# A change to a kernel

A Trainium2 kernel in raw Bass. Each change is traced through the code before it is run; then its result is given, and at the end why.

## The inputs

From the reference program:

~~~python
kernel_name = 'mk_flamingo_gated_d2_seqx_r4_68ba2a'
~~~

The reference program's inputs, by name, type and shape:

~~~text
x: float32 [8, 100, 256]
ctx_1024: float32 [8, 361, 256]
mask_BxSxS2_bk1: bool [8, 100, 361]
g_xattn: float32 [2]
g_ffn: float32 [2]
L0_xattn_Wq: float32 [256, 256]
L0_xattn_bq: float32 [256]
L0_xattn_Wk: float32 [256, 256]
L0_xattn_bk: float32 [256]
L0_xattn_Wv: float32 [256, 256]
L0_xattn_bv: float32 [256]
L0_ffn_w_router: float32 [16, 256]
L0_ffn_gate_up_proj: float32 [16, 256, 1024]
L0_ffn_down_proj: float32 [16, 512, 256]
L0_ffn_w_gate: float32 [512, 256]
L0_ffn_w_up: float32 [512, 256]
L0_ffn_w_down: float32 [256, 512]
L1_xattn_wq: float32 [256, 256]
L1_xattn_wk: float32 [256, 256]
L1_xattn_wv: float32 [256, 256]
L1_xattn_wo: float32 [256, 256]
L1_xattn_bo: float32 [256]
L1_ffn_Wq: float32 [256, 256]
L1_ffn_Wk_c: float32 [256, 64]
L1_ffn_Wv_c: float32 [256, 64]
L1_ffn_Wk: float32 [64, 256]
L1_ffn_Wv: float32 [64, 256]
L1_ffn_Wo: float32 [256, 256]
L1_ffn_W_shared_in: float32 [256, 1024]
L1_ffn_W_shared_out: float32 [512, 256]
L1_ffn_W1_shared: float32 [256, 1024]
L1_ffn_W2_experts: float32 [8, 512, 256]
L1_ffn_Wg_gate: float32 [256, 2]
L1_ffn_We_gate: float32 [256, 8]
L1_ffn_group_bias: float32 [2]
L1_ffn_expert_bias: float32 [8]
L1_ffn_norm1_w: float32 [256]
L1_ffn_norm2_w: float32 [256]
~~~

## The kernel

This version passes the check below. Parts that the changes do not touch are left out, as marked.

~~~python
import numpy as np
import concourse.bass as bass
from concourse import mybir
from contextlib import ExitStack
NB, T, D = 8, 100, 256
CTX = 361
KT = D // 128
KEYS = 121
NJ = 3
CPAD = KEYS * NJ
CEV = CTX + 1
NT = NB * T
HALF = NT // 2
NH, DH = 16, 16
NG = NH // 4
F = 512
FT = F // 128
NE, CAP = 16, 64
NPAIR = NE // 2
NSLOT = NE * CAP
FULL = CAP
SKIP = 1 << 20
NX, EPG = 8, 4
DC = 64
LN_EPS, RMS_EPS = 1e-5, 1e-6
NEG = -1000000000.0
RING = 3
LAST_IN_CTX = max(i for i in range(NPAIR) if i % RING == RING - 1)
SB = [0, 1, 7]
SBC = [0, 1, 7, 5]
KV_AT = [1, 3, 11, 13, 15]
ACT_COPIES = 1
HALVES = [slice(0, NG // 2 * T), slice(NG // 2 * T, NG * T)]
SWAP_PAIRS = [i ^ 1 for i in range(32)]
UPPER_HALF = [16 + i % 16 for i in range(32)]
CONSTS = dict(ident=128, headmask=8, lower=T, cos=T, sin=T, rev16=NE, base16=NE, rev8=NX)
def const_slices():
    at, out = 0, {}
    for name, width in CONSTS.items():
        out[name] = slice(at, at + width)
        at += width
    return out, at
def build(nc, A, out):
    f32, f32r, i32, u8 = mybir.dt.float32, mybir.dt.float32r, mybir.dt.int32, mybir.dt.uint8
    ALU, ACT, AX = mybir.AluOpType, mybir.ActivationFunctionType, mybir.AxisListType
    ctx = ExitStack()
    with ctx:
        def sb(name, shape, dt=f32):
            return ctx.enter_context(nc.sbuf_tensor(name, shape, dt))
        def sem(name):
            return ctx.enter_context(nc.semaphore(name))
        cs, ncols = const_slices()
        consts = sb("consts", [128, ncols])
        ident = consts[:, cs["ident"]]
        ones = sb("ones", [128, CPAD])
        zero_rows = sb("zero_rows", [128, D])
        minus_half = sb("minus_half", [T, NB])
        gates = sb("gates", [128, 4])
        tg = sb("tg", [128, 4])
        x = sb("x", [T, NB, D])
        hN = sb("hN", [T, NB, D])
        hT = sb("hT", [128, KT, NT])
        bn6 = sb("bn6", [T, NB, 6])
        mv = sb("mv", [T, NB, 2])
        std = sb("std", [T, NB])
        rstd = sb("rstd", [T, NB])
        GU = KT * 2 * F
        EW = GU + FT * D
        ctxbuf = sb("ctxbuf", [128, 2 * EW])
        ctxT = ctxbuf[:, 0:KT * NB * CPAD].rearrange("p (k b c) -> p k b c", k=KT, b=NB)
        brow = {n: sb("row_" + n, [T, D]) for n in ("bv", "bo", "n1", "n2")}
        grow = sb("grow", [T, D])
        big = sb("big", [128, NB * NJ * D + 256])
        ctxN = big[:, 0:NB * NJ * D].rearrange("p (b j d) -> p b j d", b=NB, j=NJ)
        arena = sb("arena", [128, 6656 + 320])
        def carve(start, *dims, rows=128):
            n = int(np.prod(dims))
            names = "abcd"[:len(dims)]
            part = arena[0:rows, start:start + n]
            if len(dims) == 1:
                return part
            return part.rearrange(f"p ({' '.join(names)}) -> p {' '.join(names)}",
                                  **dict(zip(names[:-1], dims[:-1])))
        W = KT * D
        wq0 = carve(0, KT, D)
        wk0 = carve(W, KT, D)
        wv0 = carve(2 * W, KT, D)
        fold = carve(3 * W, KT, D)
        keep = carve(4 * W, 2, CTX, rows=T)
        drop = carve(4 * W + 2 * CTX, 2, CTX, rows=T)
        sc = carve(4 * W + 4 * CTX, 2, CTX, rows=T)
        bqk = sb("bqk", [128, 2, KT])
        foldv = sb("foldv", [128, 4])
        fold0 = sb("fold0", [1, 1])
        tT = sb("tT", [128, KT, NT])
        sil = sb("sil", [128, 2, F])
        row_T = sil[:].rearrange("p a b -> p (a b)")
        cT = row_T[0:1, 0:NT]
        ccol = sb("ccol", [T, NB])
        mask8 = sb("mask8", [T, NB, CTX], u8)
        NP_ = 4
        prob = sb("prob", [T, NP_, CPAD])
        nmx = sb("nmx", [T, 4, NB])
        rsum = sb("rsum", [T, NB])
        rg = sb("rg", [T, NB])
        pT = carve(4 * W + 6 * CTX, 2, NJ * T)
# ... lines 107 to 133 left out
        krT = kflat.rearrange("p (k t) -> p k t", k=KT)
        vpad = carve(0, 2, NJ, NH * 32)
        qbd = carve(2 * NJ * NH * 32, 2, KT, 8 * T)
        den = big[:, 1600:1600 + NG * T]
        attT = big[:, 2000:2000 + 2 * NG * T].rearrange("p (u g t) -> p u g t", u=2, g=NG)
# ... lines 139 to 144 left out
        wge = wflat[:, 3 * W:3 * W + KT * (2 + NX)].rearrange("p (k n) -> p k n", k=KT)
        avsb = big[:, 5200:5200 + 2 * NG * T].rearrange("p (u g t) -> p u g t", u=2, g=NG)
        kvcT = big[:, 3600:3600 + NT]
        rot = big[:, 4400:4400 + KT * NT]
# ... lines 149 to 155 left out
        with nc.sbuf_tensor("ring", [128, RING - 1, 2, EW], f32) as ring:
# ... lines 157 to 162 left out
        def part(start, *dims):
            names = "abcd"[:len(dims)]
            return split[:, start:start + int(np.prod(dims))].rearrange(
                f"p ({' '.join(names)}) -> p {' '.join(names)}", **dict(zip(names[:-1], dims[:-1])))
        NHP = NH // 2
# ... lines 168 to 172 left out
        PB = [ctx.enter_context(nc.psum_tensor(f"pb{i}", [128, 512], f32)) for i in range(8)]
        def bank3(i, a, n, rows=128):
            return PB[i][0:rows, 0:a * n].rearrange("p (a n) -> p a n", a=a)
        S = {}
        def s(name):
            if name not in S:
                S[name] = sem(name)
            return S[name]
# ... lines 181 to 203 left out
        def _(sp):
# ... lines 205 to 236 left out
            def load_pair(i):
                for e in range(2):
                    sp.dma_start(pairs[i % RING][:, e, 0:GU].rearrange("p (k n) -> p k n", k=KT),
                                 A["L0_ffn_gate_up_proj"][2 * i + e].rearrange("(k p) n -> p k n", p=128)) \
                        .then_inc(s(f"ld_ring{i % RING}"), 16)
                    sp.dma_start(pairs[i % RING][:, e, GU:].rearrange("p (k n) -> p k n", k=FT),
                                 A["L0_ffn_down_proj"][2 * i + e].rearrange("(k p) n -> p k n", p=128)) \
                        .then_inc(s(f"ld_ring{i % RING}"), 16)
# ... lines 245 to 285 left out
            def store_k(b):
                sp.wait_ge(s("c_kl"), b + 1)
                for hl in range(2):
                    sp.dma_start(kx_dram[b, hl].rearrange("(k p) c -> p k c", p=128), kx[:, hl].bitcast(f32)).then_inc(s("c_kst"), 16)
            def load_k(b):
                sp.wait_ge(s("c_kst"), 32 * (b + 1))
                if b >= 2:
                    sp.wait_ge(s("c_s"), NH * (b - 1))
                for odd in range(2):
                    for r in range(4):
                        at = 64 * odd + DH * r
                        sp.dma_start(k4[b % 2][at:at + DH].bitcast(f32),
                                     kx_dram[b, r % 2].rearrange("(h o d) c -> o d h c", o=2, d=DH)[odd]) \
                            .then_inc(s(f"c_k4_{b % 2}"), 16)
            def store_q(half):
                sp.wait_ge(s("c_ql"), half + 1)
                for hl in range(2):
                    sp.dma_start(qx_dram[hl, :, HALF * half:HALF * (half + 1)].rearrange("(k p) c -> p k c", p=128),
                                 qx[:, hl, :, HALF * half:HALF * (half + 1)].bitcast(f32)).then_inc(s("c_qst"), 16)
            def load_q(two):
                if two >= 2:
                    sp.wait_ge(s("c_s"), 2 * NH * (two - 1))
                for odd in range(2):
                    for r in range(4):
                        at = 64 * odd + DH * r
                        sp.dma_start(q4[at:at + DH, two % 2].bitcast(f32),
                                     qx_dram[r // 2, :, 2 * T * two:2 * T * (two + 1)]
                                     .rearrange("(h o d) c -> o d h c", o=2, d=DH)[odd]).then_inc(s(f"c_q4_{two % 2}"), 16)
# ... lines 314 to 323 left out
            for b in range(2, NB):
                store_k(b)
                load_k(b)
                if b >= 4 and b % 2 == 0:
                    load_q(b // 2)
            sp.wait_ge(s("c_s"), NB * NH)
            for i, n in enumerate(("L1_ffn_W_shared_in", "L1_ffn_W1_shared")):
                sp.dma_start(wgu2[:, i], A[n].rearrange("(k p) n -> p k n", p=128)).then_inc(s("ld_we"), 16)
# ... lines 332 to 347 left out
            def inverse_root(st, a=0, z=NB, part=0):
                pool.wait_ge(s("n_var"), turn(st) + part + 1)
                nc.gpsimd.tensor_tensor(rstd[:, a:z], std[:, a:z], minus_half[:, a:z], ALU.pow) \
                    .then_inc(s("n_std"), 1)
# ... lines 352 to 383 left out
            def spread_queries(b, done):
                q = qT[:, :, T * b:T * b + T].unsqueeze(2).to_broadcast([128, KT, 8, T])
                m = consts[:, cs["headmask"]].unsqueeze(1).unsqueeze(3).to_broadcast([128, KT, 8, T])
                nc.gpsimd.tensor_tensor(qbd[:, b % 2].rearrange("p k (h t) -> p k h t", h=8), q, m, ALU.mult) \
                    .then_inc(done, 1)
            def low_part(dst, whole, high, done):
                nc.gpsimd.tensor_tensor(dst, whole, high.bitcast(f32), ALU.subtract).then_inc(done, 1)
            def k_low(b):
                pool.wait_ge(s("c_kh"), b + 1)
                low_part(kx[:, 1], kraw[:, b % 2, :, 0:CEV], kx[:, 0], s("c_kl"))
# ... lines 394 to 416 left out
        def _(act):
            def ln_act(st):
                for g in range(NB // 2):
                    act.wait_ge(s("n_tp"), NB // 2 * turn(st) + g + 1)
                    nc.scalar.activation(hT[:, :, 2 * T * g:2 * T * (g + 1)], bank3(g % 2, KT, 2 * T), ACT.Copy) \
                        .then_inc(s("n_hT"), 1)
# ... lines 423 to 477 left out
            def xg_copy(i):
                act.wait_ge(s("b_xt"), i + 1)
                if i >= 2:
                    act.wait_ge(s("b_gu"), i - 1)
                nc.scalar.activation(xgT[:, i % 2], bank3(6, KT, 128), ACT.Copy).then_inc(s("b_xtsb"), 1)
            xg_copy(0)
            for i in range(NPAIR + 1):
                if i < NPAIR:
                    act.wait_ge(s("b_gu"), i + 1)
                    act.wait_ge(s("b_hid"), 2 * FT)
                    if i >= 2:
                        act.wait_ge(s("b_au"), i - 1)
                    nc.scalar.activation(sil[:, i % 2, :], PB[2 * (i % 2)][:, :], ACT.Silu).then_inc(s("b_esil"), 1)
                if i + 1 < NPAIR:
                    xg_copy(i + 1)
                if i >= 1:
                    p = i - 1
                    act.wait_ge(s("b_y"), p + 1)
                    if p >= 2:
                        act.wait_ge(s(f"b_yst{p % 2}"), 16 * (p // 2))
                    nc.scalar.activation(yb[:, p % 2, :], PB[5][:, 0:D], ACT.Copy).then_inc(s("b_ysb"), 1)
            act.wait_ge(s("o_flag"), 1)
            over = act.value_load(flag[0:1, 0:1], min_val=0, max_val=NT)
            with act.If(over > 0):
                with act.Fori(0, NE) as e:
                    for b in range(NB):
                        act.wait_ge(s("o_gu"), NB * e + (b + 1))
                        nc.scalar.activation(sil[0:T, 0, :], PB[0][0:T, :], ACT.Silu, scale=ocol[:, b:b + 1]) \
                            .then_inc(s("o_sil"), 1)
            def q_copy(st):
                for u in range(2 * KT):
                    half, n = u // KT, u % KT
                    cut = slice(HALF * half, HALF * (half + 1))
                    act.wait_ge(s(st + "_q"), u + 1)
                    nc.scalar.activation(qT[:, n, cut], PB[4 + u % 2][:, 0:HALF], ACT.Copy,
                                         scale=float(DH) ** -0.5).then_inc(s(st + "_qsb"), 1)
                    if st == "c" and n == KT - 1:
                        act.wait_ge(s("c_qsb"), u + 1)
                        nc.scalar.activation(qx[:, 0, :, cut], qT[:, :, cut], ACT.Copy).then_inc(s("c_qh"), 1)
            def kv_copy(b, i):
                act.wait_ge(s("c_pr"), 5 * b + i + 1)
                if i < KT:
                    if b >= 2:
                        act.wait_ge(s("c_kl"), b - 1)
                    nc.scalar.activation(kraw[:, b % 2, i, :], PB[6][:, 0:CPAD], ACT.Copy).then_inc(s("c_prsb"), 1)
                else:
                    nc.scalar.activation(vpad[0:KEYS, b % 2, i - KT, :].rearrange("p (h c) -> p h c", c=32)[:, :, 0:DH],
                                         PB[6][0:KEYS, 0:D].rearrange("p (h c) -> p h c", c=DH), ACT.Copy) \
                        .then_inc(s("c_prsb"), 1)
            def k_high(b):
                act.wait_ge(s("c_prsb"), 5 * b + KT)
                if b >= 1:
                    act.wait_ge(s("c_kst"), 32 * b)
                nc.scalar.activation(kx[:, 0], kraw[:, b % 2, :, 0:CEV], ACT.Copy).then_inc(s("c_kh"), 1)
            for b in range(2):
                for i in range(5):
                    kv_copy(b, i)
                    if b == 0 and i == KT - 1:
                        k_high(0)
            ln_act("c")
            q_copy("c")
            k_high(1)
            def sums_copy(quad):
                act.wait_ge(s("c_av"), quad + 1)
                if quad >= 8:
                    act.wait_ge(s("c_att"), quad // NG - 1)
                nc.scalar.activation(avsb[:, quad // NG % 2, quad % NG, :], PB[4][:, 0:T], ACT.Copy) \
                    .then_inc(s("c_avsb"), 1)
            for n in range(NB * NH):
                b, h = n // NH, n % NH
                act.wait_ge(s("c_max"), n + 1)
                if n >= 4:
                    act.wait_ge(s("c_pt"), n - 3)
                nc.scalar.activation(prob[:, n % 4, 0:CTX], PB[SBC[n % 4]][0:T, 0:CTX], ACT.Exp,
                                     bias=nmx[:, n % 4, 0:1]).then_inc(s("c_p"), 1)
                if n >= 2 and (n - 2) % 4 == ACT_COPIES:
                    m = n - 2
                    act.wait_ge(s("c_pt"), m + 1)
                    if m >= 8:
                        act.wait_ge(s("c_av"), m // 4 - 1)
                    nc.scalar.activation(pTq[0:KEYS, m % 8, :], PB[2 + m % 2][0:KEYS, 0:NJ * T], ACT.Copy) \
                        .then_inc(s("c_pta"), 1)
                if n % 4 == 0 and n >= 8:
                    sums_copy(n // 4 - 2)
                if 1 <= b < NB - 1 and h in KV_AT:
                    kv_copy(b + 1, KV_AT.index(h))
                    if h == KV_AT[KT - 1]:
                        k_high(b + 1)
            for quad in range(NB * NG - 2, NB * NG):
                sums_copy(quad)
            ln_act("d")
            q_copy("d")
            for half in range(2):
                act.wait_ge(s("d_kvc"), half + 1)
                nc.scalar.activation(kvcT[:, HALF * half:HALF * (half + 1)], PB[6 + half][:, 0:HALF], ACT.Copy) \
                    .then_inc(s("d_kvcsb"), 1)
            for u in range(2 * KT):
                n, half = u // 2, u % 2
                act.wait_ge(s("d_k"), u + 1)
                nc.scalar.activation(krT[:, n, HALF * half:HALF * (half + 1)], PB[4 + u % 2][:, 0:HALF], ACT.Copy) \
                    .then_inc(s("d_ksb"), 1)
            def v_copy(b):
                act.wait_ge(s("d_v"), b + 1)
                nc.scalar.activation(vpad[0:T, b % 2, 0, :].rearrange("p (h c) -> p h c", c=32)[:, :, 0:DH],
                                     PB[6][0:T, 0:D].rearrange("p (h c) -> p h c", c=DH), ACT.Copy).then_inc(s("d_vsb"), 1)
            def d_probs_copy(m):
                act.wait_ge(s("d_pt"), m + 1)
                if m >= 2:
                    act.wait_ge(s("d_av"), m - 1)
                nc.scalar.activation(pT4[0:T, m % 2, :], PB[2 + m % 2][0:T, 0:4 * T], ACT.Copy).then_inc(s("d_ptsb"), 1)
            v_copy(0)
            for n in range(4 * NB):
                b, g = n // 4, n % 4
                if n >= 2:
                    d_probs_copy(n - 2)
                act.wait_ge(s("d_shift"), n + 1)
                nc.scalar.activation(prob4[:, n % 3, :], prob4[:, n % 3, :], ACT.Exp).then_inc(s("d_p"), 1)
                if g == 0 and b >= 1:
                    v_copy(b)
            for m in range(4 * NB - 2, 4 * NB):
                d_probs_copy(m)
            for b in range(NB):
                act.wait_ge(s("d_x2"), b + 1)
                if b >= 4:
                    act.wait_ge(s("d_sq"), b - 3)
                nc.scalar.activation(row_T[0:T, D * (b % 4):D * (b % 4) + D], hN[:, b, :], ACT.Square, accum_out=rsum[:, b:b + 1]).then_inc(s("d_sq"), 1)
            for g in range(NB // 2):
                act.wait_ge(s("n_tp"), NB // 2 * turn("e") + g + 1)
                nc.scalar.activation(hT[:, :, 2 * T * g:2 * T * (g + 1)], bank3(g % 2, KT, 2 * T), ACT.Copy) \
                    .then_inc(s("n_hT"), 1)
            for half in range(2):
                act.wait_ge(s("e_gT"), half + 1)
                nc.scalar.activation(row_T[0:2 + NX, HALF * half:HALF * (half + 1)], PB[2 + half][0:2 + NX, 0:HALF], ACT.Copy) \
                    .then_inc(s("e_gTsb"), 1)
            act.wait_ge(s("e_gx"), 1)
            nc.scalar.activation(ge[:], gl[:], ACT.Exp).then_inc(s("e_gexp"), 1)
            act.wait_ge(s("e_g"), 1)
            for u in range(4 * FT):
                act.wait_ge(s("e_gu"), u + 1)
                if u >= 2:
                    act.wait_ge(s("e_hid"), u - 1)
                nc.scalar.activation(sil[:, u % 2, 0:HALF], PB[2 * u % 8][:, 0:HALF], ACT.Silu).then_inc(s("e_sil"), 1)
            act.wait_ge(s("e_hid"), 4 * FT)
            for b in range(NB):
                act.wait_ge(s("e_comb"), 5 * b + 5)
                if b >= 4:
                    act.wait_ge(s("f_sq"), b - 3)
                nc.scalar.activation(row_T[0:T, D * (b % 4):D * (b % 4) + D], hN[:, b, :], ACT.Square, accum_out=rsum[:, b:b + 1]).then_inc(s("f_sq"), 1)
        @block.vector
        def _(dve):
            steps = [0]
            def link(ins):
                steps[0] += 1
                ins.then_inc(s("dve_step"), 1)
                dve.wait_ge(s("dve_step"), steps[0])
            def bc(ap, n):
                return ap.unsqueeze(2).to_broadcast([ap.shape[0], ap.shape[1], n])
            def batch_stats(b, done):
                dve.wait_ge(done, b + 1)
                nc.vector.bn_stats(bn6[:, b, :], x[:, b, :]).then_inc(s("stats"), 1)
            def ln_dve(st):
                dve.wait_ge(s("stats"), NB * (turn(st) + 1))
                for b in range(NB):
                    last = nc.vector.bn_aggr(mv[:, b, :], bn6[:, b, :])
                link(last)
                nc.vector.tensor_scalar(std[:], mv[:, :, 1], LN_EPS, None, ALU.add).then_inc(s("n_var"), 1)
                dve.wait_ge(s("n_std"), turn(st) + 1)
                for b in range(NB):
                    nc.vector.tensor_scalar(hN[:, b, :], x[:, b, :], mv[:, b, 0:1], rstd[:, b:b + 1],
                                            ALU.subtract, ALU.mult).then_inc(s("n_hN"), 1)
# ... lines 648 to 689 left out
            def over_b(ap):
                return ap.unsqueeze(1).to_broadcast([T, NB, ap.shape[-1]])
# ... lines 692 to 711 left out
            link(nc.vector.tensor_tensor(oscale[:], oh[:], bc(r1[:, 8, :], NE), ALU.mult))
            for b in range(NB):
                nc.vector.tensor_scalar(xs[:, b, :], hN[:, b, :], r1[:, 1, b:b + 1], None, ALU.mult).then_inc(s("b_xs"), 1)
            dve.wait_ge(s("o_count"), 1)
            link(nc.vector.tensor_reduce(r1[0:1, 9, 0:1], PB[5][0:1, 0:NB], AX.X, ALU.add))
            nc.vector.tensor_copy(flag[:], r1[0:1, 9, 0:1]).then_inc(s("o_flag"), 1)
            for u in range(2 * FT):
                f, half = u // 2, u % 2
                dve.wait_ge(s("b_sil"), u + 1)
                nc.vector.tensor_tensor(hid[:, f, HALF * half:HALF * (half + 1)], sil[:, u % 2, 0:HALF],
                                        PB[(2 * u + 1) % 8][:, 0:HALF], ALU.mult).then_inc(s("b_hid"), 1)
            for i in range(NPAIR + 1):
                if i >= 1:
                    p = i - 1
                    dve.wait_ge(s("b_at"), p + 1)
                    if p >= 2:
                        dve.wait_ge(s("b_y"), p - 1)
                    nc.vector.tensor_copy(auT[:, p % 2], bank3(4, FT, 128)).then_inc(s("b_atsb"), 1)
                    dve.wait_ge(s("b_sd"), p + 1)
                    nc.vector.scalar_tensor_tensor(out=x[:, p, :], in0=PB[7][0:T, 0:D], scalar=tg[0:T, 2:3],
                                                   in1=x[:, p, :], op0=ALU.mult, op1=ALU.add).then_inc(s("b_sdres"), 1)
                if i < NPAIR:
                    dve.wait_ge(s("b_esil"), i + 1)
                    if i >= 2:
                        dve.wait_ge(s("b_at"), i - 1)
                    nc.vector.tensor_tensor(au[:, i % 2, :], sil[:, i % 2, :], PB[2 * (i % 2) + 1][:, :], ALU.mult) \
                        .then_inc(s("b_au"), 1)
            dve.wait_ge(s("b_sdres"), NB)
            for b in range(NB):
                dve.wait_ge(s(f"b_gat{b // 4}"), 64)
                nc.vector.scalar_tensor_tensor(out=x[:, b, :], in0=hN[:, b, :], scalar=tg[0:T, 2:3], in1=x[:, b, :],
                                               op0=ALU.mult, op1=ALU.add).then_inc(s("b_res"), 1)
            dve.wait_ge(s("b_res"), NB)
            over = dve.value_load(flag[0:1, 0:1], min_val=0, max_val=NT)
            with dve.If(over > 0):
                nc.vector.memset(ocol[:], 0.0).then_inc(s("o_res"), 1)
                with dve.Fori(0, NE) as e:
                    dve.wait_ge(s("o_res"), NB * e + 1)
                    nc.vector.tensor_copy(ocol[:], oscale[:, :, bass.ds(e, 1)].rearrange("t b e -> t (b e)")) \
                        .then_inc(s("o_col"), 1)
                    dve.wait_ge(s("o_col"), e + 1)
                    for b in range(NB):
                        dve.wait_ge(s("o_sil"), NB * e + (b + 1))
                        nc.vector.scalar_tensor_tensor(out=au[0:T, 0, :], in0=PB[1][0:T, :], scalar=ocol[:, b:b + 1],
                                                       in1=sil[0:T, 0, :], op0=ALU.mult, op1=ALU.mult).then_inc(s("o_au"), 1)
                        dve.wait_ge(s("o_at"), NB * e + (b + 1))
                        nc.vector.tensor_copy(auT[:, 0, :, 0:T], bank3(4, FT, T)).then_inc(s("o_atsb"), 1)
                        dve.wait_ge(s("o_y"), NB * e + (b + 1))
                        nc.vector.scalar_tensor_tensor(out=x[:, b, :], in0=PB[5][0:T, 0:D], scalar=tg[0:T, 2:3],
                                                       in1=x[:, b, :], op0=ALU.mult, op1=ALU.add).then_inc(s("o_res"), 1)
                dve.wait_ge(s("o_res"), NB * NE + 1)
            for b in range(NB):
                batch_stats(b, s("b_res"))
            ln_dve("c")
            link(nc.vector.tensor_scalar(grow[:], brow["bo"][:], tg[0:T, 1:2], None, ALU.mult))
            link(nc.vector.tensor_tensor(x[:], x[:], grow[:].unsqueeze(1).to_broadcast([T, NB, D]), ALU.add))
            def normalise(b, bank, st, cols=slice(0, NG * T)):
                dve.wait_ge(s("d_av" if st == "d" else "c_avsb"), 4 * b + 4)
                if b >= 2:
                    dve.wait_ge(s(st + "_y"), b - 1)
                sums = bank.rearrange("p g t -> p (g t)")[:, cols]
                link(nc.vector.stream_shuffle(den[:, cols], sums, UPPER_HALF))
                link(nc.vector.reciprocal(den[:, cols], den[:, cols]))
                last = nc.vector.tensor_tensor(attT[:, b % 2].rearrange("p g t -> p (g t)")[:, cols], sums, den[:, cols],
                                               ALU.mult)
                if cols.stop == NG * T:
                    last.then_inc(s(st + "_att"), 1)
                else:
                    link(last)
            def c_residual(b):
                dve.wait_ge(s("c_y"), b + 1)
                nc.vector.scalar_tensor_tensor(out=x[:, b, :], in0=PB[6][0:T, 0:D], scalar=tg[0:T, 1:2],
                                               in1=x[:, b, :], op0=ALU.mult, op1=ALU.add).then_inc(s("c_res"), 1)
                batch_stats(b, s("c_res"))
            for n in range(NB * NH + 2):
                b, h = n // NH, n % NH
                if n < NB * NH:
                    dve.wait_ge(s("c_s"), n + 1)
                    if n >= 4:
                        dve.wait_ge(s("c_p"), n - 3)
                    nc.vector.tensor_reduce(nmx[:, n % 4, 0:1], PB[SBC[n % 4]][0:T, 0:CTX], AX.X, ALU.max, negate=True) \
                        .then_inc(s("c_max"), 1)
                if n >= 2 and (n - 2) % 4 != ACT_COPIES:
                    m = n - 2
                    dve.wait_ge(s("c_pt"), m + 1)
                    if m >= 8:
                        dve.wait_ge(s("c_av"), m // 4 - 1)
                    nc.vector.tensor_copy(pTq[0:KEYS, m % 8, :], PB[2 + m % 2][0:KEYS, 0:NJ * T]).then_inc(s("c_ptsb"), 1)
                if 1 <= b < NB and h in (4, 6):
                    normalise(b - 1, avsb[:, (b - 1) % 2], "c", HALVES[h // 2 - 2])
                if 1 <= b < NB and h == 9:
                    c_residual(b - 1)
            for cols in HALVES:
                normalise(NB - 1, avsb[:, (NB - 1) % 2], "c", cols)
            c_residual(NB - 1)
            ln_dve("d")
            def rotate(t, st):
                flat = t.rearrange("p k t -> p (k t)")
                tab = lambda n: consts[:, cs[n]].unsqueeze(1).to_broadcast([128, KT * NB, T])
                w3 = lambda ap: ap.rearrange("p (m t) -> p m t", t=T)
                nc.vector.stream_shuffle(rot, flat, SWAP_PAIRS).then_inc(s("d_swap"), 1)
                dve.wait_ge(s("d_swap"), 1 if st == "q" else 2)
                link(nc.vector.tensor_tensor(w3(rot), w3(rot), tab("sin"), ALU.mult))
                dve.wait_ge(s("d_cos"), 1 if st == "q" else 2)
                nc.vector.tensor_tensor(flat, flat, rot, ALU.add).then_inc(s("d_rot"), 1)
            dve.wait_ge(s("d_qsb"), 2 * KT)
            rotate(qT, "q")
            dve.wait_ge(s("d_ksb"), 2 * KT)
            dve.wait_ge(s("d_rot"), 1)
            rotate(krT, "k")
            def d_residual(b):
                dve.wait_ge(s("d_y"), b + 1)
                nc.vector.tensor_tensor(hN[:, b, :], PB[6][0:T, 0:D], hN[:, b, :], ALU.add).then_inc(s("d_x2"), 1)
            for n in range(4 * NB):
                b, g = n // 4, n % 4
                if b >= 3 and g == 0:
                    d_residual(b - 3)
                dve.wait_ge(s("d_s"), n + 1)
                if n >= 3:
                    dve.wait_ge(s("d_pt"), n - 2)
                sc4 = PB[SB[n % 3]][0:T, 0:4 * T].rearrange("p (h t) -> p h t", h=4)
                link(nc.vector.tensor_reduce(nmx[:, n % 4, 0:4], sc4, AX.X, ALU.max))
                nc.vector.tensor_tensor(prob4[:, n % 3, :].rearrange("p (h t) -> p h t", h=4), sc4,
                                        bc(nmx[:, n % 4, 0:4], T), ALU.subtract).then_inc(s("d_shift"), 1)
                if b >= 1 and g == 2:
                    normalise(b - 1, bank3(4 + (b - 1) % 2, NG, T), "d")
            d_residual(NB - 3)
            d_residual(NB - 2)
            normalise(NB - 1, bank3(4 + (NB - 1) % 2, NG, T), "d")
            d_residual(NB - 1)
            dve.wait_ge(s("d_sq"), NB)
            nc.vector.tensor_scalar(std[:], rsum[:], 1.0 / D, RMS_EPS, ALU.mult, ALU.add).then_inc(s("n_var"), 1)
            dve.wait_ge(s("n_std"), turn("e") + 1)
            for b in range(NB):
                nc.vector.scalar_tensor_tensor(out=hN[:, b, :], in0=hN[:, b, :], scalar=rstd[:, b:b + 1], in1=brow["n1"][:],
                                               op0=ALU.mult, op1=ALU.mult).then_inc(s("n_hN"), 1)
            link(nc.vector.tensor_scalar(grow[:], brow["n2"][:], tg[0:T, 3:4], None, ALU.mult))
            dve.wait_ge(s("e_g"), 1)
            dve.wait_ge(s("ld_wc"), 16 * 13)
            link(nc.vector.tensor_tensor(gl[:], PB[4][0:T, 0:NB * (2 + NX)].rearrange("p (b e) -> p b e", b=NB),
                                         gbias[:].unsqueeze(1).to_broadcast([T, NB, 2 + NX]), ALU.add))
            link(nc.vector.tensor_reduce(r1[:, 0, :], gl[:, :, 0:2], AX.X, ALU.max))
            nc.vector.tensor_reduce(r1[:, 1, :], gl[:, :, 2:2 + EPG], AX.X, ALU.max)
            link(nc.vector.tensor_reduce(r1[:, 2, :], gl[:, :, 2 + EPG:], AX.X, ALU.max))
            link(nc.vector.tensor_tensor(gl[:, :, 0:2], gl[:, :, 0:2], bc(r1[:, 0, :], 2), ALU.subtract))
            nc.vector.tensor_tensor(gl[:, :, 2:2 + EPG], gl[:, :, 2:2 + EPG], bc(r1[:, 1, :], EPG), ALU.subtract)
            nc.vector.tensor_tensor(gl[:, :, 2 + EPG:], gl[:, :, 2 + EPG:], bc(r1[:, 2, :], EPG), ALU.subtract) \
                .then_inc(s("e_gx"), 1)
            dve.wait_ge(s("e_gexp"), 1)
            for i, (a, z) in enumerate(((0, 2), (2, 2 + EPG), (2 + EPG, 2 + NX))):
                last = nc.vector.tensor_reduce(r1[:, 3 + i, :], ge[:, :, a:z], AX.X, ALU.add)
            link(last)
            link(nc.vector.reciprocal(r1[:, 3:6, :], r1[:, 3:6, :]))
            for i, (a, z) in enumerate(((0, 2), (2, 2 + EPG), (2 + EPG, 2 + NX))):
                last = nc.vector.tensor_tensor(ge[:, :, a:z], ge[:, :, a:z], bc(r1[:, 3 + i, :], z - a), ALU.mult)
            link(last)
            link(nc.vector.tensor_tensor(r1[:, 6, :], ge[:, :, 0], ge[:, :, 1], ALU.is_ge))
            link(nc.vector.tensor_tensor(r1[:, 7, :], ge[:, :, 0], ge[:, :, 1], ALU.max))
            link(nc.vector.tensor_tensor(r1[:, 8, :], r1[:, 6, :], r1[:, 7, :], ALU.mult))
            link(nc.vector.tensor_tensor(r1[:, 9, :], r1[:, 7, :], r1[:, 8, :], ALU.subtract))
            nc.vector.tensor_tensor(ge[:, :, 2:2 + EPG], ge[:, :, 2:2 + EPG], bc(r1[:, 8, :], EPG), ALU.mult)
            link(nc.vector.tensor_tensor(ge[:, :, 2 + EPG:], ge[:, :, 2 + EPG:], bc(r1[:, 9, :], EPG), ALU.mult))
            pe_ = ge[:, :, 2:]
            o8, k8, s8 = oh[:, :, 0:NX], key[:, :, 0:NX], pos[:, :, 0:NX]
            rev8 = consts[0:T, cs["rev8"]].unsqueeze(1).to_broadcast([T, NB, NX])
# ... lines 877 to 922 left out
        def _(pe):
            def mm(o, l, r, start, stop):
                return nc.tensor.matmul(o, l, r, start=start, stop=stop)
            def ln_pe(st):
                for g in range(NB // 2):
                    pe.wait_ge(s("n_hN"), NB * turn(st) + 2 * g + 2)
                    if g >= 2:
                        pe.wait_ge(s("n_hT"), NB // 2 * turn(st) + g - 1)
                    for k in range(KT):
                        for bb in range(2):
                            at = (2 * k + bb) * T
                            last = nc.tensor.transpose(PB[g % 2][:, at:at + T], hN[:, 2 * g + bb, 128 * k:128 * k + 128],
                                                       ident[0:T, 0:T])
                    last.then_inc(s("n_tp"), 1)
# ... lines 937 to 1030 left out
            def shared_gu(u):
                f, half = u // 2, u % 2
                if u >= 4:
                    pe.wait_ge(s("b_hid"), u - 3)
                for w in range(2):
                    for k in range(KT):
                        last = mm(PB[(2 * u + w) % 8][:, 0:HALF], wgu[:, k, w, 128 * f:128 * f + 128],
                                  hT[:, k, HALF * half:HALF * (half + 1)], k == 0, k == KT - 1)
                last.then_inc(s("b_sgu"), 1)
# ... lines 1040 to 1051 left out
            def slots_T(i):
                pe.wait_ge(s(f"b_xg{i // 2}"), 16)
                if i >= 1:
                    pe.wait_ge(s("b_xtsb"), i)
                for k in range(KT):
                    last = nc.tensor.transpose(PB[6][:, 128 * k:128 * k + 128], xg[:, i, 128 * k:128 * k + 128], ident)
                last.then_inc(s("b_xt"), 1)
# ... lines 1059 to 1088 left out
                    if p >= 1:
                        pe.wait_ge(s("b_ysb"), p)
                    for f in range(FT):
                        for e in range(2):
                            last = mm(PB[5][CAP * e:CAP * e + CAP, 0:D], auT[:, p % 2, f, CAP * e:CAP * e + CAP],
                                      pairs[p % RING][:, e, GU + D * f:GU + D * f + D], f == 0, f == FT - 1)
                    last.then_inc(s("b_y"), 1)
            over = pe.value_load(flag[0:1, 0:1], min_val=0, max_val=NT)
            with pe.If(over > 0):
                pe.wait_ge(s("b_ysb"), NPAIR)
                with pe.Fori(0, NE) as e:
                    pe.wait_ge(s("o_ld"), 32 * e + 32)
                    pe.wait_ge(s("o_col"), e + 1)
                    for b in range(NB):
                        pe.wait_ge(s("o_res"), NB * e + (b + 1))
                        for w in range(2):
                            for k in range(KT):
                                at = (2 * k + w) * F
                                last = mm(PB[w][0:T, :], hT[:, k, T * b:T * b + T], ring[:, 0, 0, at:at + F],
                                          k == 0, k == KT - 1)
                        last.then_inc(s("o_gu"), 1)
                        pe.wait_ge(s("o_au"), NB * e + (b + 1))
                        for f in range(FT):
                            last = nc.tensor.transpose(PB[4][:, T * f:T * f + T], au[0:T, 0, 128 * f:128 * f + 128],
                                                       ident[0:T, 0:T])
                        last.then_inc(s("o_at"), 1)
                        pe.wait_ge(s("o_atsb"), NB * e + (b + 1))
                        for f in range(FT):
                            last = mm(PB[5][0:T, 0:D], auT[:, 0, f, 0:T], ring[:, 0, 0, GU + D * f:GU + D * f + D],
                                      f == 0, f == FT - 1)
                        last.then_inc(s("o_y"), 1)
            pe.wait_ge(s("ld_wc"), 16 * 13)
            pe.wait_ge(s("ld_ctxT"), 32 * KT)
            def queries(st, w):
                pe.wait_ge(s("n_hT"), NB // 2 * (turn(st) + 1))
                for u in range(2 * KT):
                    half, n = u // KT, u % KT
                    if u >= 2:
                        pe.wait_ge(s(st + "_qsb"), u - 1)
                    for m in range(KT):
                        last = mm(PB[4 + u % 2][:, 0:HALF], w[:, m, 128 * n:128 * n + 128],
                                  hT[:, m, HALF * half:HALF * (half + 1)], m == 0, m == KT - 1)
                    last.then_inc(s(st + "_q"), 1)
            def kv_part(b, i):
                if 5 * b + i >= 1:
                    pe.wait_ge(s("c_prsb"), 5 * b + i)
                if b >= 2 and i == 2:
                    pe.wait_ge(s("c_res"), b - 1)
                for k in range(KT):
                    if i < KT:
                        last = mm(PB[6][:, 0:CPAD], wc[:, 1, k, 128 * i:128 * i + 128], ctxT[:, k, b, :], k == 0, k == KT - 1)
                    else:
                        j = i - KT
                        last = mm(PB[6][0:KEYS, 0:D], ctxT[:, k, b, KEYS * j:KEYS * j + KEYS], wc[:, 2, k, :],
                                  k == 0, k == KT - 1)
                last.then_inc(s("c_pr"), 1)
            def out_projection(b, st, w):
                pe.wait_ge(s(st + "_att"), b + 1)
                if st == "c":
                    pe.wait_ge(s("c_prsb"), 5 * (b + 2) + 2 if b + 2 < NB else 5 * NB)
                else:
                    pe.wait_ge(s("d_vsb"), min(b + 3, NB))
                if b >= 1:
                    pe.wait_ge(s("c_res" if st == "c" else "d_x2"), b)
                for g in range(NG):
                    last = mm(PB[6][0:T, 0:D], attT[:, b % 2, g, :], w[:, g, :], g == 0, g == NG - 1)
                last.then_inc(s(st + "_y"), 1)
            for b in range(2):
                for i in range(5):
                    kv_part(b, i)
            ln_pe("c")
            queries("c", wc[:, 0])
            pe.wait_ge(s("c_vones"), 1)
            pe.wait_ge(s("c_qsb"), 2 * KT)
            for n in range(NB * NH + 3):
                b, h = n // NH, n % NH
                if n < NB * NH:
                    if h == 0:
                        pe.wait_ge(s(f"c_k4_{b % 2}"), 128 * (b // 2 + 1))
                        pe.wait_ge(s(f"c_q4_{b // 2 % 2}"), 128 * (b // 4 + 1))
                    if n >= 4:
                        pe.wait_ge(s("c_p"), n - 3)
                    rows = slice(64 * (h % 2), 64 * (h % 2) + 64)
                    mm(PB[SBC[n % 4]][0:T, 0:CEV], q4[rows, b // 2 % 2, h // 2, T * (b % 2):T * (b % 2) + T],
                       k4[b % 2][rows, h // 2, :], True, True).then_inc(s("c_s"), 1)
                if 2 <= n <= NB * NH + 1:
                    m = n - 2
                    pe.wait_ge(s("c_p"), m + 1)
                    if m >= 2 and (m - 2) % 4 == ACT_COPIES:
                        pe.wait_ge(s("c_pta"), (m - 2) // 4 + 1)
                    elif m >= 2:
                        pe.wait_ge(s("c_ptsb"), m - 1 - (m - 2 - ACT_COPIES + 4) // 4)
                    for j in range(NJ):
                        last = nc.tensor.transpose(PB[2 + m % 2][0:KEYS, T * j:T * j + T],
                                                   prob[:, m % 4, KEYS * j:KEYS * j + KEYS], ident[0:T, 0:T])
                    last.then_inc(s("c_pt"), 1)
                if n >= 3 and (n - 3) % 4 == 3:
                    quad = (n - 3) // 4
                    bq, g = quad // NG, quad % NG
                    pe.wait_ge(s("c_ptsb"), 3 * quad + 3)
                    pe.wait_ge(s("c_pta"), quad + 1)
                    if g == 0:
                        pe.wait_ge(s("c_prsb"), 5 * bq + 5)
                    if quad >= 1:
                        pe.wait_ge(s("c_avsb"), quad)
                    for j in range(NJ):
                        for q in range(4):
                            hh = 4 * g + q
                            last = mm(PB[4][32 * q:32 * q + 32, 0:T],
                                      vpad[0:KEYS, bq % 2, j, 32 * hh:32 * hh + 32],
                                      pTq[0:KEYS, (4 * quad + q) % 8, T * j:T * j + T], j == 0, j == NJ - 1)
                    last.then_inc(s("c_av"), 1)
                if 1 <= b < NB - 1 and h in KV_AT:
                    kv_part(b + 1, KV_AT.index(h))
                if 1 <= b < NB and h == 8:
                    out_projection(b - 1, "c", wo[:, 0])
            out_projection(NB - 1, "c", wo[:, 0])
            ln_pe("d")
            pe.wait_ge(s("ld_wd"), 16 * 8)
            queries("d", wq2)
            for half in range(2):
                for k in range(KT):
                    last = mm(PB[6 + half][:, 0:HALF], wkvc[:, k, :], hT[:, k, HALF * half:HALF * (half + 1)],
                              k == 0, k == KT - 1)
                last.then_inc(s("d_kvc"), 1)
            pe.wait_ge(s("d_kvcsb"), 2)
            pe.wait_ge(s("d_qsb"), 2 * KT)
            for u in range(2 * KT):
                n, half = u // 2, u % 2
                if u >= 2:
                    pe.wait_ge(s("d_ksb"), u - 1)
                mm(PB[4 + u % 2][:, 0:HALF], wkv2[:, 0, 128 * n:128 * n + 128], kvcT[:, HALF * half:HALF * (half + 1)],
                   True, True).then_inc(s("d_k"), 1)
            def values(b):
                if b >= 1:
                    pe.wait_ge(s("d_vsb"), b)
                if b >= 3:
                    pe.wait_ge(s("d_x2"), b - 2)
                mm(PB[6][0:T, 0:D], kvcT[:, T * b:T * b + T], wkv2[:, 1, :], True, True).then_inc(s("d_v"), 1)
            values(0)
            pe.wait_ge(s("d_rot"), 2)
            for n in range(4 * NB + 3):
                b, g = n // 4, n % 4
                if n < 4 * NB:
                    if g == 0:
                        pe.wait_ge(s("d_qbd"), b + 1)
                    if n >= 3:
                        pe.wait_ge(s("d_shift"), n - 2)
                    for q in range(4):
                        h = 4 * g + q
                        last = mm(PB[SB[n % 3]][0:T, T * q:T * q + T], qbd[:, b % 2, h // 8, T * (h % 8):T * (h % 8) + T],
                                  krT[:, h // 8, T * b:T * b + T], True, True)
                    last.then_inc(s("d_s"), 1)
                if 2 <= n <= 4 * NB + 1:
                    m = n - 2
                    pe.wait_ge(s("d_p"), m + 1)
                    if m >= 2:
                        pe.wait_ge(s("d_ptsb"), m - 1)
                    for q in range(4):
                        last = nc.tensor.transpose(PB[2 + m % 2][0:T, T * q:T * q + T], prob4[:, m % 3, T * q:T * q + T],
                                                   ident[0:T, 0:T])
                    last.then_inc(s("d_pt"), 1)
                if n >= 3:
                    m = n - 3
                    bq, g2 = m // 4, m % 4
                    pe.wait_ge(s("d_ptsb"), m + 1)
                    if g2 == 0:
                        pe.wait_ge(s("d_vsb"), bq + 1)
                        if bq >= 2:
                            pe.wait_ge(s("d_att"), bq - 1)
                    for q in range(4):
                        hh = 4 * g2 + q
                        last = mm(PB[4 + bq % 2][32 * q:32 * q + 32, T * g2:T * g2 + T],
                                  vpad[0:T, bq % 2, 0, 32 * hh:32 * hh + 32], pT4[0:T, m % 2, T * q:T * q + T], True, True)
                    last.then_inc(s("d_av"), 1)
                if g == 0 and 1 <= b < NB:
                    values(b)
                if 2 <= b < NB and g == 2:
                    out_projection(b - 2, "d", wo[:, 1])
            out_projection(NB - 2, "d", wo[:, 1])
            out_projection(NB - 1, "d", wo[:, 1])
            ln_pe("e")
            pe.wait_ge(s("n_hT"), NB // 2 * (turn("e") + 1))
            for half in range(2):
                for k in range(KT):
                    last = mm(PB[2 + half][0:2 + NX, 0:HALF], wge[:, k, :], hT[:, k, HALF * half:HALF * (half + 1)],
                              k == 0, k == KT - 1)
                last.then_inc(s("e_gT"), 1)
            def e_gu(u):
                which, f, half = u // (2 * FT), u // 2 % FT, u % 2
                if u >= 4:
                    pe.wait_ge(s("e_hid"), u - 3)
                for w in range(2):
                    for k in range(KT):
                        last = mm(PB[(2 * u + w) % 8][:, 0:HALF], wgu2[:, which, k, F * w + 128 * f:F * w + 128 * f + 128],
                                  hT[:, k, HALF * half:HALF * (half + 1)], k == 0, k == KT - 1)
                last.then_inc(s("e_gu"), 1)
# ... lines 1286 to 1309 left out
def kernel(**inputs):
# ... lines 1311 to 1338 left out
    A = {}
    for n, a in arrays.items():
        A[n] = nc.dram_tensor("in_" + n, a.shape, mybir.dt.from_np(a.dtype), kind="ExternalInput").ap()
    A["xs_dram"] = nc.dram_tensor("xs_dram", (NSLOT, D), mybir.dt.float32).ap()
    A["y_dram"] = nc.dram_tensor("y_dram", (NSLOT, D), mybir.dt.float32).ap()
    A["kx_dram"] = nc.dram_tensor("kx_dram", (NB, 2, D, CEV), mybir.dt.float32).ap()
    A["qx_dram"] = nc.dram_tensor("qx_dram", (2, D, NT), mybir.dt.float32).ap()
    out = nc.dram_tensor("out", (NB, T, D), mybir.dt.float32, kind="ExternalOutput").ap()
# ... lines 1347 to 1350 left out
~~~

## The check

Each version is built for the chip and then run in the instruction-level simulator with its race detector on. The run must end, and the outputs must be finite and agree with the reference within bounds. A version can fail by a data race, a semaphore race, a deadlock, NaN or inf, wrong values, a read of memory that it has not written, or a refusal by the build. The simulator fills memory that was never written with NaN and refuses most reads of bytes that still belong to an earlier tile.

## Change 1, to the kernel above

~~~diff
--- before.py
+++ after.py
@@ -28,7 +28,7 @@
 LAST_IN_CTX = max(i for i in range(NPAIR) if i % RING == RING - 1)
 SB = [0, 1, 7]
 SBC = [0, 1, 7, 5]
-KV_AT = [1, 3, 11, 13, 15]
+KV_AT = [1, 3, 12, 14, 15]
 ACT_COPIES = 1
 HALVES = [slice(0, NG // 2 * T), slice(NG // 2 * T, NG * T)]
 SWAP_PAIRS = [i ^ 1 for i in range(32)]
@@ -550,14 +550,14 @@
                     act.wait_ge(s("c_pt"), n - 3)
                 nc.scalar.activation(prob[:, n % 4, 0:CTX], PB[SBC[n % 4]][0:T, 0:CTX], ACT.Exp,
                                      bias=nmx[:, n % 4, 0:1]).then_inc(s("c_p"), 1)
-                if n >= 2 and (n - 2) % 4 == ACT_COPIES:
-                    m = n - 2
+                if n >= 3 and (n - 3) % 4 == ACT_COPIES:
+                    m = n - 3
                     act.wait_ge(s("c_pt"), m + 1)
                     if m >= 8:
                         act.wait_ge(s("c_av"), m // 4 - 1)
                     nc.scalar.activation(pTq[0:KEYS, m % 8, :], PB[2 + m % 2][0:KEYS, 0:NJ * T], ACT.Copy) \
                         .then_inc(s("c_pta"), 1)
-                if n % 4 == 0 and n >= 8:
+                if n % 4 == 1 and n >= 9:
                     sums_copy(n // 4 - 2)
                 if 1 <= b < NB - 1 and h in KV_AT:
                     kv_copy(b + 1, KV_AT.index(h))
@@ -783,7 +783,7 @@
                 nc.vector.scalar_tensor_tensor(out=x[:, b, :], in0=PB[6][0:T, 0:D], scalar=tg[0:T, 1:2],
                                                in1=x[:, b, :], op0=ALU.mult, op1=ALU.add).then_inc(s("c_res"), 1)
                 batch_stats(b, s("c_res"))
-            for n in range(NB * NH + 2):
+            for n in range(NB * NH + 3):
                 b, h = n // NH, n % NH
                 if n < NB * NH:
                     dve.wait_ge(s("c_s"), n + 1)
@@ -791,15 +791,15 @@
                         dve.wait_ge(s("c_p"), n - 3)
                     nc.vector.tensor_reduce(nmx[:, n % 4, 0:1], PB[SBC[n % 4]][0:T, 0:CTX], AX.X, ALU.max, negate=True) \
                         .then_inc(s("c_max"), 1)
-                if n >= 2 and (n - 2) % 4 != ACT_COPIES:
-                    m = n - 2
+                if n >= 3 and (n - 3) % 4 != ACT_COPIES:
+                    m = n - 3
                     dve.wait_ge(s("c_pt"), m + 1)
                     if m >= 8:
                         dve.wait_ge(s("c_av"), m // 4 - 1)
                     nc.vector.tensor_copy(pTq[0:KEYS, m % 8, :], PB[2 + m % 2][0:KEYS, 0:NJ * T]).then_inc(s("c_ptsb"), 1)
-                if 1 <= b < NB and h in (4, 6):
-                    normalise(b - 1, avsb[:, (b - 1) % 2], "c", HALVES[h // 2 - 2])
-                if 1 <= b < NB and h == 9:
+                if 1 <= b < NB and h in (6, 8):
+                    normalise(b - 1, avsb[:, (b - 1) % 2], "c", HALVES[h // 2 - 3])
+                if 1 <= b < NB and h == 11:
                     c_residual(b - 1)
             for cols in HALVES:
                 normalise(NB - 1, avsb[:, (NB - 1) % 2], "c", cols)
@@ -1160,7 +1160,7 @@
             queries("c", wc[:, 0])
             pe.wait_ge(s("c_vones"), 1)
             pe.wait_ge(s("c_qsb"), 2 * KT)
-            for n in range(NB * NH + 3):
+            for n in range(NB * NH + 5):
                 b, h = n // NH, n % NH
                 if n < NB * NH:
                     if h == 0:
@@ -1171,8 +1171,8 @@
                     rows = slice(64 * (h % 2), 64 * (h % 2) + 64)
                     mm(PB[SBC[n % 4]][0:T, 0:CEV], q4[rows, b // 2 % 2, h // 2, T * (b % 2):T * (b % 2) + T],
                        k4[b % 2][rows, h // 2, :], True, True).then_inc(s("c_s"), 1)
-                if 2 <= n <= NB * NH + 1:
-                    m = n - 2
+                if 3 <= n <= NB * NH + 2:
+                    m = n - 3
                     pe.wait_ge(s("c_p"), m + 1)
                     if m >= 2 and (m - 2) % 4 == ACT_COPIES:
                         pe.wait_ge(s("c_pta"), (m - 2) // 4 + 1)
@@ -1182,8 +1182,8 @@
                         last = nc.tensor.transpose(PB[2 + m % 2][0:KEYS, T * j:T * j + T],
                                                    prob[:, m % 4, KEYS * j:KEYS * j + KEYS], ident[0:T, 0:T])
                     last.then_inc(s("c_pt"), 1)
-                if n >= 3 and (n - 3) % 4 == 3:
-                    quad = (n - 3) // 4
+                if n >= 5 and (n - 5) % 4 == 3:
+                    quad = (n - 5) // 4
                     bq, g = quad // NG, quad % NG
                     pe.wait_ge(s("c_ptsb"), 3 * quad + 3)
                     pe.wait_ge(s("c_pta"), quad + 1)
@@ -1200,7 +1200,7 @@
                     last.then_inc(s("c_av"), 1)
                 if 1 <= b < NB - 1 and h in KV_AT:
                     kv_part(b + 1, KV_AT.index(h))
-                if 1 <= b < NB and h == 8:
+                if 1 <= b < NB and h == 10:
                     out_projection(b - 1, "c", wo[:, 0])
             out_projection(NB - 1, "c", wo[:, 0])
             ln_pe("d")
~~~

### Trace

1. The diff, hunk by hunk.
- `KV_AT` goes from `[1, 3, 11, 13, 15]` to `[1, 3, 12, 14, 15]`. This moves `kv_part` (PE, PB[6]) and `kv_copy` (ACT, PB[6] to `kraw`/`vpad`), with `c_pr`, `c_prsb`, `c_res`.
- ACT loop: the copy PB[2 + m % 2] to `pTq` now uses `m = n - 3` (`c_pt`, `c_av`, `c_pta`); `sums_copy` fires at `n % 4 == 1 and n >= 9` (PB[4] to `avsb`, `c_avsb`).
- DVE loop: the range becomes `NB * NH + 3`; the copy uses `m = n - 3` (`c_ptsb`); `normalise` runs at h = 6 and 8 with `HALVES[h // 2 - 3]`; `c_residual` runs at h = 11.
- PE loop: the range becomes `NB * NH + 5`; transposes use `m = n - 3`, AV `quad = (n - 5) // 4`, and `out_projection` runs at h = 10.

2. `KV_AT` and vpad reuse. `kv_copy(b + 1, 2..4)` overwrites `vpad[:, (b + 1) % 2]`, last read by AV of batch b-1. Can the write overtake those reads? The last such quad is 4b-1, issued on PE at n = 4(4b-1)+8 = 16b+4. `kv_part(b + 1, 2)` at h = 12 waits `c_res >= b`. That increment comes from `c_residual(b - 1)`, which follows `c_y`, then `c_att`, then `c_avsb >= 4b`, then `c_av >= 4b`. The chain covers every read. DVE issues the residual at h = 11, before PE needs it at h = 12, so this wait adds no cycle.

3. PB[6]. `out_projection(b - 1)` at h = 10 lies between `kv_part` at h = 3 and h = 12, and waits `c_prsb >= 5(b+1)+2`, which the ACT copy at h = 3 supplies. For b = 7 it waits 40, all supplied during b = 6. The kv matmul at h = 12 waits for the residual that reads PB[6]. The pair 14, 15 is ordered by `pe.wait_ge(s("c_prsb"), 5 * b + i)`: ACT copies at h = 14, before it needs h = 15. Closed.

4. `sums_copy` and `normalise`. ACT n = 9 gives quad 0, n = 125 gives 29, and the tail does 30 and 31, so none is missing. Quad 4b-1 is copied at n = 16b+5, that is h = 5, after PE issues it at h = 4. DVE's `normalise` at h = 6 waits `c_avsb >= 4b`, which is available. `HALVES[6 // 2 - 3]` is index 0 and h = 8 gives index 1, so the second half carries the `c_att` increment as `normalise` requires. `avsb` reuse at quad 8 (ACT n = 41) waits `c_att >= 1`, given by DVE in batch 1.

5. First trips of the probability pipeline. PE n = 3 transposes m = 0; DVE n = 3 copies m = 0; PE n = 4 transposes m = 1; ACT n = 4 has (4-3) % 4 = 1, so it copies m = 1. ACT's exp at n = 4 overwrites `prob` slot 0 and waits `c_pt >= 1`, from PE's m = 0 at n = 3. PE n = 5 transposes m = 2 into PB[2] and waits for the DVE copy of m = 0. PE n = 8 issues quad 0, which needs m = 0..3: DVE's m = 3 comes at its n = 6 and ACT's m = 1 at its n = 4. No circular wait arises here.

6. Middle trip. At PE n = 64, m = 61 and quad = 59 // 4 = 14 with 59 % 4 = 3. The waits are `c_ptsb >= 45` and `c_pta >= 15`. ACT's fifteenth copy is m = 57, at its n = 60, so it is met. `pTq` reuse, for example m = 64 onto slot 0, waits `c_av >= 15`, which covers quad 14 (m = 56..59). The slots hold.

7. Last trips, engine by engine. DVE's range was extended to 131, so its n = 130 reaches m = 127. PE's range 133 reaches m = 127 at n = 130 and quad 31 at n = 132. Does ACT reach its last copy? Its loop remains `for n in range(NB * NH):`, which is 0..127. The copies satisfy `(n - 3) % 4 == ACT_COPIES`, so n = 4, 8, ..., 124, with m = 1, 5, ..., 121. That is 31 copies. m = 125 would need n = 128, which this loop never has. Before the change, m = 125 fell at n = 127.

8. Does DVE take m = 125 instead? Its condition `(n - 3) % 4 != ACT_COPIES` excludes n = 128, since 125 % 4 = 1. After the loop ACT goes on with `sums_copy(30)` and `sums_copy(31)`, then `ln_act("d")`. In the printed code `c_pta` is incremented only in the ACT copy, so it ends at 31.

9. Follow PE. At n = 128, quad 30 asks `c_pta >= 31` and `c_ptsb >= 93`; both are met (m up to 123). At n = 129, m = 126 checks `c_ptsb >= 126 - 1 - 127 // 4 = 94`, the DVE copies through m = 124, and it is met. At n = 130, m = 127: (127 - 2) % 4 = 1, so `pe.wait_ge(s("c_pta"), (m - 2) // 4 + 1)` asks for 125 // 4 + 1 = 32. The value stays 31 and PE stops there.

10. The other engines. ACT finishes `sums_copy(30)` once `c_av >= 31`, then `sums_copy(31)` waits `c_av >= 32`, which needs PE's n = 132. DVE at n = 130 waits `c_pt >= 128`, which needs PE's m = 127. All three are stuck. Nothing later on ACT could supply the missing `c_pta`, as no later printed line touches it.

11. Is any fault met earlier? The score banks PB[0, 1, 7, 5] and `nmx` keep their `c_p` waits unchanged. PB[2]/PB[3] writes still wait for the copy of m-2. PB[4] writes wait `c_avsb >= quad`, with sums q-1 copied at ACT n = 4q+5, before PE's n = 4q+8. No unordered pair turned up. Lines left out hold parts of all five engines' programs; nothing printed suggests that they increment `c_pta`.

12. Weighing. The lag was raised from 2 to 3 on ACT without extending its range, so the copy of m = 125 is never issued. The wait for `c_pta >= 32` cannot be met on any schedule, and it comes after many clean iterations. The forecast is a deadlock near the end of the cross-attention loop, with PE stuck at n = 130.

Verdict before the run: it deadlocks (chance of passing: 2 in 100).

### Result

The version deadlocked.

~~~text
DeadlockException: Deadlock detected!
simulate(): machine quiescent with 23 timeline(s) still parked — deadlock:
  core 0 I-1492: parked on SemWait { wait: SyncWait { sync_type: semaphore, id: 213, ant_name: Some("c_av"), wait_mode: sem_ge_imm, wait_value: Some(32), wait_reg: None }, receive_overhead_ns: 4 }
  core 0 I-3078: parked on SemWait { wait: SyncWait { sync_type: semaphore, id: 210, ant_name: Some("c_pt"), wait_mode: sem_ge_imm, wait_value: Some(128), wait_reg: None }, receive_overhead_ns: 11 }
  core 0 I-354: parked on SemWait { wait: SyncWait { sync_type: semaphore, id: 251, ant_name: Some("f_out"), wait_mode: sem_ge_imm, wait_value: Some(2), wait_reg: None }, receive_overhead_ns: 0 }
  core 0 I-495: parked on SemWait { wait: SyncWait { sync_type: semaphore, id: 116, ant_name: Some("n_var"), wait_mode: sem_ge_imm, wait_value: Some(4), wait_reg: None }, receive_overhead_ns: 35 }
[cut]
~~~

## Trying a fix

Steps 7 to 9 found this fault. `c_av` 32 is ACT's wait in `sums_copy(31)` and `c_pt` 128 is DVE's for m = 127; both await PE, held at `c_pta` >= 32. The repair supplies ACT's missing copy of m = 125; the DVE and PE ranges suffice.

~~~diff
--- before.py
+++ after.py
@@ -544,11 +544,12 @@
                 nc.scalar.activation(avsb[:, quad // NG % 2, quad % NG, :], PB[4][:, 0:T], ACT.Copy) \
                     .then_inc(s("c_avsb"), 1)
-            for n in range(NB * NH):
+            for n in range(NB * NH + 1):
                 b, h = n // NH, n % NH
-                act.wait_ge(s("c_max"), n + 1)
-                if n >= 4:
-                    act.wait_ge(s("c_pt"), n - 3)
-                nc.scalar.activation(prob[:, n % 4, 0:CTX], PB[SBC[n % 4]][0:T, 0:CTX], ACT.Exp,
-                                     bias=nmx[:, n % 4, 0:1]).then_inc(s("c_p"), 1)
+                if n < NB * NH:
+                    act.wait_ge(s("c_max"), n + 1)
+                    if n >= 4:
+                        act.wait_ge(s("c_pt"), n - 3)
+                    nc.scalar.activation(prob[:, n % 4, 0:CTX], PB[SBC[n % 4]][0:T, 0:CTX], ACT.Exp,
+                                         bias=nmx[:, n % 4, 0:1]).then_inc(s("c_p"), 1)
                 if n >= 3 and (n - 3) % 4 == ACT_COPIES:
                     m = n - 3
~~~

ACT's added trip n = 128 issues only the copy of m = 125, after `c_pt` >= 126 and `c_av` >= 30, both supplied by PE without that copy. It brings `c_pta` to 32, so PE reaches quad 31. `sums_copy` and `kv_copy` do not fire at n = 128, and the guard keeps `c_p` at 128. The remaining risk is an ordering fault in the shifted schedule or left-out lines that the deadlock hid; the printed waits show none. Chance of passing: 92 in 100.

The patched version passed the check.

The run ended with outputs within bounds, so ACT's trip n = 128 cures the fault and no ordering fault showed behind the deadlock; the patched version was not run on a chip. The patch adds no wait beyond the two that the issued copy of m = 125 carries, and gives up nothing of the change. The copy of m = 125 could also stand after ACT's loop, before `sums_copy(30)`.

## Why change 1 failed

The rule, from the code: a wait for at least a count can be met only if the increments issued add up to that count. Before the change, the lag of 2 put m = 125 at n = 127, the last trip of ACT's range, so all 32 copies were issued. A chip would hang too; the Trainium skill, in "Debugging Trainium Hangs", lists an unsatisfiable set of semaphore waits as a cause.

The trace in hindsight. The forecast was right. Step 7 decided it by counting 31 ACT copies against the unchanged range; step 9 found the wait for 32. Step 11 rested partly on left-out lines for the absence of another `c_pta` increment; the results agree. The patched version keeps `KV_AT`, the lags, the `normalise` placement and `ACT_COPIES = 1`, so its pass settles, for the simulator, the doubts closed in steps 2 to 6.

To carry over. When a software-pipeline lag is raised, check for each engine that its loop range still reaches the last index assigned to it, and compare the final increment count with the largest wait. A work-splitting constant such as `ACT_COPIES` decides whether that last index fits.
